# A change to a kernel

A Trainium2 kernel in Tile for eight cores. Each change is traced through the code before it is run; then its result is given, and at the end why.

## The reference

~~~python
import numpy as np
import jax
import jax.numpy as jnp
def _softmax(x, axis=-1):
    return jax.nn.softmax(x, axis=axis)
def _gelu(x):
    return jax.nn.gelu(x, approximate=True)
def _silu(x):
    return jax.nn.silu(x)
def _sigmoid(x):
    return jax.nn.sigmoid(x)
def _layernorm(x, axis=-1, eps=1e-05):
    m = jnp.mean(x, axis=axis, keepdims=True)
    v = jnp.var(x, axis=axis, keepdims=True)
    return (x - m) / jnp.sqrt(v + eps)
def _scatter_add(tgt, idx, src, axis=0):
    return tgt.at[idx].add(src)
def _segment_sum(src, seg, n):
    return jax.ops.segment_sum(src, seg, n)
kernel_name = 'mk_rec_standalone_d1_rec_r8_39ea29'
def setup_float32(seed: int=0):
    np.random.seed(seed)
    _w = jnp.asarray
    def _rec_inputs():
        import jax
        import jax.numpy as jnp
        _rk = jax.random.key(0)
        r_features = jax.random.uniform(jax.random.fold_in(_rk, 1), (512, 2, 5128), jnp.float32, 0.0, 1)
        r_stm = 0.00782532 + 1.00527 * jax.random.normal(jax.random.fold_in(_rk, 2), (512, 2, 1), jnp.float32)
        return (r_features, r_stm)
    r_features, r_stm = _rec_inputs()
    def _L0_rec_setup():
        import jax, jax.numpy as jnp
        import numpy as np
        B, P, NUM_FEATURES, M = (512, 2, 5128, 512)
        key = jax.random.key(0)
        ks = jax.random.split(key, 8)
        return {'features': jax.random.uniform(ks[0], (B, P, NUM_FEATURES), dtype=jnp.float32), 'stm': jax.random.normal(ks[1], (B, P, 1), dtype=jnp.float32), 'W_ft': jax.random.normal(ks[2], (M, NUM_FEATURES), dtype=jnp.float32) * 0.01, 'b_ft': jax.random.normal(ks[3], (M,), dtype=jnp.float32) * 0.01, 'W1': jax.random.normal(ks[4], (32, 2 * M), dtype=jnp.float32) * 0.05, 'b1': jax.random.normal(ks[5], (32,), dtype=jnp.float32) * 0.05, 'W2': jax.random.normal(ks[6], (1, 32), dtype=jnp.float32) * 0.1, 'b2': jax.random.normal(ks[7], (1,), dtype=jnp.float32) * 0.1}
    _L0_rec_all = _L0_rec_setup()
    _L0_rec_in = {k: v for k, v in _L0_rec_all.items() if k in ('W_ft', 'b_ft', 'W1', 'b1', 'W2', 'b2')}
    del _L0_rec_all
    return {'r_features': r_features, 'r_stm': r_stm, 'L0_rec_W_ft': _L0_rec_in['W_ft'], 'L0_rec_b_ft': _L0_rec_in['b_ft'], 'L0_rec_W1': _L0_rec_in['W1'], 'L0_rec_b1': _L0_rec_in['b1'], 'L0_rec_W2': _L0_rec_in['W2'], 'L0_rec_b2': _L0_rec_in['b2']}
def reference_float32(r_features, r_stm, L0_rec_W_ft, L0_rec_b_ft, L0_rec_W1, L0_rec_b1, L0_rec_W2, L0_rec_b2):
    import jax
    import jax.numpy as jnp
    def _L0_rec_ref(features, stm, W_ft, b_ft, W1, b1, W2, b2):
        import jax, jax.numpy as jnp
        import numpy as np
        B, P, NUM_FEATURES, M = (512, 2, 5128, 512)
        w = jnp.einsum('bpf,mf->bpm', features, W_ft) + b_ft
        accumulator = stm * w
        l1_x = jnp.clip(accumulator, 0.0, 1.0).reshape(features.shape[0], -1)
        l2_x = jnp.clip(l1_x @ W1.T + b1, 0.0, 1.0)
        return l2_x @ W2.T + b2
    y = _L0_rec_ref(r_features, r_stm, L0_rec_W_ft, L0_rec_b_ft, L0_rec_W1, L0_rec_b1, L0_rec_W2, L0_rec_b2)
    return y
_drawn_inputs = setup_float32
def setup_float32(seed=0):
    import zlib
    import numpy as np
    out = dict(_drawn_inputs(seed))
    spreads = {}
    factors = {'L0_rec_b_ft': 2.8}
    for name, (base, spread) in spreads.items():
        noise = np.random.default_rng([zlib.crc32(name.encode()), seed]).standard_normal(out[name].shape)
        drawn = base * np.exp(spread * noise) if base else spread * noise
        out[name] = jnp.asarray(drawn.astype(out[name].dtype))
    for name, factor in factors.items():
        out[name] = (out[name] * factor).astype(out[name].dtype)
    return out
def setup_inputs():
    return {k: jnp.asarray(v).astype(jnp.bfloat16) for k, v in setup_float32(0).items()}
def reference(**inputs):
    out = reference_float32(**{k: v.astype(jnp.float32) for k, v in inputs.items()})
    return jax.tree.map(lambda v: v.astype(jnp.bfloat16), out)
~~~

## The kernel

This version passes the check below.

~~~python
from concourse import bass, mybir
from concourse.libnrt import (
    PhysicalAddress,
    get_dma_mask_from_physical,
    logical_to_physical_core_id,
)
from concourse.masks import make_identity
CHIP = 8
NODE = 128
AX = ("core_a", "core_b", "hbm")
KT = 5
FS = 641
PAIRS = [("A", 6), ("B", 4), ("C", 2)]
STEP = {2 * _j + _s: (_n, _q, _s) for _j, (_n, _q) in enumerate(PAIRS) for _s in range(2)}
STEP |= {6 + _h: ("s", 1, _h) for _h in range(2)}
QW, QO = 256, 96
LEAD = (0, 0, 0, QO)
def input_shard_spec():
    return {
        "L0_rec_W_ft": (None, AX),
        "r_stm": (AX, None, None),
    }
def _mask(src, dst, n):
    free = get_dma_mask_from_physical(src, dst)
    eng = [e for e in range(16) if free >> e & 1][:n]
    return sum(1 << e for e in eng), len(eng)
def kernel(tc, ins, outs):
    nc = tc.nc
    bf = mybir.dt.bfloat16
    f32 = mybir.dt.float32
    A = mybir.AluOpType
    ET = mybir.EngineType
    F = mybir.ActivationFunctionType
    X, W = ins["r_features"], ins["L0_rec_W_ft"]
    Xr = X[:, :, :].rearrange("b p f -> (b p) f")
    out = outs[0]
    with (
        tc.sbuf_pool(name="s", bufs=1) as pool,
        tc.psum_pool(name="ring", bufs=4) as ring,
        tc.psum_pool(name="pone", bufs=1) as pone,
    ):
        wn = [pool.tile([128, FS], bf, name=f"wn{mb}") for mb in range(4)]
        xn = pool.tile([128, 640], bf, name="xn")
        xa = pool.tile([128, 4, QO + QW], bf, name="xa")
        xp = {n: pool.tile([128, j, QO + QW], bf, name=f"xp{n}") for n, j in (("B0", 4), ("B1", 4), ("C", 8))}
        xb = pool.tile([128, 4, QO + QW], bf, name="xb")
        xo = pool.tile([128, 640], bf, name="xo")
        wt = pool.tile([128, KT, 512], bf, name="wt")
        xt = [pool.tile([128, KT, 128], bf, name=f"xt{i}") for i in range(8)]
        part = [pool.tile([128, 512], bf, name=f"part{s}") for s in range(6)]
        part += [pool.tile([128, 256], bf, name=f"part6{h}") for h in range(2)]
        recv = {f"{n}{j}": pool.tile([128, 512], bf, name=f"recv{n}{j}") for n, _ in PAIRS for j in range(2)}
        recv |= {f"s{h}": pool.tile([128, 256], bf, name=f"recvs{h}") for h in range(2)}
        sums = {n: pool.tile([128, 512], bf, name=f"sum{n}") for n in ("A", "B", "AB", "AC", "all")}
        ident = pool.tile([128, 128], bf, name="ident")
        diag = pool.tile([128, 128], bf, name="diag")
        junk = pool.tile([128, 512], bf, name="junk")
        xlt = pool.tile([9, 128], bf, name="xlt")
        stm_b = pool.tile([9, 128], bf, name="stm_b")
        xl9 = pool.tile([128, 128], bf, name="xl9")
        wl9 = pool.tile([128, 512], bf, name="wl9")
        wlr = pool.tile([1, 512], bf, name="wlr")
        stm_c = pool.tile([128, 1], bf, name="stm_c")
        stm_f = pool.tile([128, 1], f32, name="stm_f")
        w1n = pool.tile([128, 8, 32], bf, name="w1n")
        w1t = pool.tile([128, 8, 32], bf, name="w1t")
        b1r = pool.tile([1, 32], bf, name="b1r")
        b2r = pool.tile([64, 1], bf, name="b2r")
        w1s = pool.tile([128, 8, 32], bf, name="w1s")
        w2c = pool.tile([128, 32], bf, name="w2c")
        drop = pool.tile([64, 32], f32, name="drop")
        drops = pool.tile([64, 1], f32, name="drops")
        top = pool.tile([64, 33], f32, name="top")
        rise = [pool.tile([1, 33], bf, name=f"rise{j}") for j in range(2)]
        ones = pool.tile([1, 64], bf, name="ones")
        warm = pool.tile([1, 64], bf, name="warm")
        l1 = [pool.tile([128, 128], bf, name=f"l1{h}") for h in range(4)]
        l2w = pool.tile([64, 33], f32, name="l2w")
        res = pool.tile([64, 1], bf, name="res")
        gat = nc.dram_tensor("gat", [8, 64], bf)
        bank = [pone.tile([128, 512], f32, name=f"bank{h}") for h in range(4)]
        red = [t[:, 0:128] for t in bank]
        with tc.manual_schedule(engines={ET.PE, ET.DVE, ET.Activation, ET.SP, ET.Pool}):
            make_identity(nc, ident[:])
            nc.vector.memset(junk[:], 0.0)
            nc.vector.memset(ones[:], 1.0)
            nc.vector.memset(wl9[:], 0.0)
            def xor(p, s):
                return (p | s) - (p & s)
            def quarters(dst, row, n, qs=range(4), eng=nc.sync, p=None):
                for i in qs:
                    eng.dma_start(
                        out=dst[32 * i : 32 * i + 32, :, QO - LEAD[i] : QO - LEAD[i] + QW],
                        in_=Xr[bass.ds(row(p), n), bass.ds(p * FS + 160 * i - LEAD[i], QW)].rearrange(
                            "(j b) c -> b j c", b=32
                        ),
                    )
            def row(i):
                _, q, s = STEP[i]
                return (lambda p: xor(p, 1) * 128) if i == 6 else (lambda p: (6 - (p & 6) if q == 6 else xor(p & 6, q)) * 128 + 128 * s)
            pidp = nc.gpsimd.partition_id()
            quarters(xa, row(1), 128, [3], nc.gpsimd, pidp)
            quarters(xp["B0"], row(2), 128, range(2, 4), nc.gpsimd, pidp)
            quarters(xp["B1"], row(3), 128, range(2, 4), nc.gpsimd, pidp)
            quarters(xp["C"], row(4), 256, range(2, 4), nc.gpsimd, pidp)
            stm = ins["r_stm"][:, :, :].rearrange("b p o -> (b p o)")
            with tc.collective(
                replica_groups=[list(range(8))],
                shared_outs=[r[:] for r in recv.values()] + [gat[:], wl9[0:8, :]],
                sems=6,
            ) as cc:
                nc.vector.memset(xlt[:], 1.0)
                def load_w(mb, eng):
                    eng.dma_start(out=wn[mb][:], in_=W[128 * mb : 128 * mb + 128, :])
                load_w(0, nc.sync)
                load_w(1, nc.scalar)
                load_w(2, nc.scalar)
                nc.scalar.dma_start(out=stm_c[:], in_=stm.unsqueeze(1))
                pid = nc.sync.partition_id()
                f0 = pid * FS
                nc.sync.dma_start(out=xn[:], in_=Xr[bass.ds(row(0)(pid), 128), bass.ds(f0, 640)])
                nc.vector.memset(xl9[:], 0.0)
                nc.scalar.copy(warm[:], ones[:])
                nc.vector.memset(wn[3][:, 0:512], 0.0)
                load_w(3, nc.scalar)
                quarters(xa, row(1), 128, range(3), p=pid)
                quarters(xp["B0"], row(2), 128, range(2), p=pid)
                quarters(xp["B1"], row(3), 128, range(2), p=pid)
                quarters(xp["C"], row(4), 256, range(2), p=pid)
                quarters(xb, row(6), 128, p=pid)
                nc.sync.dma_start(out=xo[:], in_=Xr[bass.ds(pid * 128, 128), bass.ds(f0, 640)])
                nc.sync.dma_start(out=stm_b[:], in_=stm.unsqueeze(0).to_broadcast([9, 128]))
                nc.sync.dma_start(
                    out=xlt[0:8, :], in_=Xr[bass.ds(pid * 128, 128), 640 : 8 * FS : FS].rearrange("n r -> r n")
                )
                w1v = ins["L0_rec_W1"][:, :].rearrange("n (c i a) -> i n c a", i=4, a=32)
                nc.gpsimd.dma_start(out=wlr[:], in_=W[:, 640:641].rearrange("m o -> o m"))
                nc.gpsimd.dma_start(out=wl9[8:9, :], in_=ins["L0_rec_b_ft"][:].unsqueeze(0))
                for i in range(4):
                    nc.sync.dma_start(out=w1n[32 * i : 32 * i + 32], in_=w1v[i])
                nc.sync.dma_start(out=w2c[:], in_=ins["L0_rec_W2"][:, :].to_broadcast([128, 32]))
                nc.sync.dma_start(out=b1r[:], in_=ins["L0_rec_b1"][:].unsqueeze(0))
                for h in range(2):
                    nc.sync.dma_start(
                        out=b2r[32 * h : 32 * h + 32], in_=ins["L0_rec_b2"][:].unsqueeze(0).to_broadcast([32, 1])
                    )
                idle = ring.tile([128, 512], f32, name="acc")
                for w in (512, 512, 512, 512, 128):
                    nc.tensor.matmul(idle[:, 0:w], lhsT=junk[:, 0:128], rhs=junk[:, 0:w], start=True, stop=True)
                def transposes(src, dst, spec):
                    v = src[:, 0:640].rearrange("p (c k) -> p k c", k=KT)
                    for t, ks, copy in spec:
                        t = t[:].bitcast(bf)[:, 0 : 128 * len(ks)].rearrange("p (k c) -> p k c", c=128)
                        for k in ks:
                            nc.tensor.transpose(t[:, k - ks[0], :], v[:, k], ident[:])
                        copy(dst[:, ks[0] : ks[-1] + 1, :], t)
                def wcols(mb):
                    return wt[:, :, 128 * mb : 128 * mb + 128]
                def dve_xpose(dst, src):
                    v = src[:, :, QO : QO + 160].rearrange("p j (a k) -> p k j a", k=KT)
                    for k in range(KT):
                        nc.vector.transpose(dst[:, k, :], v[:, k])
                def acc():
                    return ring.tile([128, 512], f32, name="acc")
                def mm(a, i, lo=0, hi=512):
                    for k in range(KT):
                        nc.tensor.matmul(a, lhsT=xt[i][:, k, :], rhs=wt[:, k, lo:hi], start=k == 0, stop=k == KT - 1)
                def into_red(src, lo, dg, mb, last=False):
                    nc.tensor.matmul(
                        red[mb], lhsT=src[:, lo : lo + 128], rhs=dg, start=False, stop=last, skip_group_check=True
                    )
                sem = {n: cc.sems[j] for n, j in zip(recv, (0, 0, 1, 1, 2, 3, 4, 3))}
                cnt = {}
                def send(steps):
                    for arm in tc.SwitchCoreId([ET.Pool], n=2 * NODE):
                        par = arm.node_id_4 & 1
                        rank = arm.logical % CHIP
                        base = arm.logical % NODE - rank
                        src = arm.pa.phys % NODE
                        for i in steps:
                            if i == 3:
                                cc.remote_dma_broadcast_einops(
                                    wl9[0:8, :], wlr[:], remote_sem=sem["A0"], repeat="R p f -> S (R p) f"
                                )
                            n, q, s = STEP[i]
                            if n == "s":
                                to, slot = rank ^ 1, f"s{s}"
                            else:
                                to, slot = ((rank & 6) ^ q) + s, f"{n}{rank & 1}"
                            dst = logical_to_physical_core_id(base + to, par, trn_type="TRN2")
                            pa = PhysicalAddress.from_phys(dst)
                            mask, cnt[slot] = _mask(src, dst, 8 if q & 4 else 16)
                            cc.remote_dma(
                                recv[slot][:], part[i][:], remote_sem=sem[slot],
                                pid=pa.pnc, routing_id=pa.rid, dma_engine_mask=mask,
                            )
                def arrived(*names, more=0, also=()):
                    cc.wait_inc(
                        sem[names[0]], more + sum(cnt[n] for n in names), acquire=[recv[n][:] for n in names] + list(also)
                    )
                def add(dst, x, y):
                    nc.vector.tensor_tensor(dst[:], x[:], y[:], op=A.add)
                vcopy, scopy = nc.vector.tensor_copy, nc.scalar.copy
                lo, hi, full = range(0, 2), range(2, 5), range(0, 5)
                transposes(wn[0], wcols(0), [(bank[0], full, vcopy)])
                transposes(wn[1], wcols(1), [(bank[1], full, scopy)])
                transposes(wn[2], wcols(2), [(bank[2], full, vcopy)])
                transposes(xn, xt[0], [(bank[3], lo, scopy), (bank[0], hi, vcopy)])
                transposes(wn[3], wcols(3), [(bank[1], lo, scopy), (bank[2], hi, vcopy)])
                dve_xpose(xt[1], xa[:])
                a = acc()
                for h in range(2):
                    mm(a[:, 256 * h : 256 * h + 256], 0, 256 * h, 256 * h + 256)
                nc.scalar.copy(part[0][:], a[:])
                dve_xpose(xt[2], xp["B0"][:])
                dve_xpose(xt[3], xp["B1"][:])
                for i in range(1, 4):
                    if i == 3:
                        nc.scalar.copy(stm_f[:], stm_c[:])
                        nc.scalar.activation(diag[:], ident[:], F.Copy, scale=stm_f[:, 0:1])
                    a = acc()
                    mm(a[:], i)
                    nc.scalar.copy(part[i][:], a[:])
                for s in range(2):
                    dve_xpose(xt[4 + s], xp["C"][:, 4 * s : 4 * s + 4, :])
                dve_xpose(xt[6], xb[:])
                for i in range(4, 6):
                    a = acc()
                    mm(a[:], i)
                    nc.scalar.copy(part[i][:], a[:])
                v = xo[:].rearrange("p (c k) -> p k c", k=KT)
                for k in range(KT):
                    t = bank[k // 4][:, 128 * (k % 4) : 128 * (k % 4) + 128]
                    nc.tensor.matmul(t, lhsT=v[:, k], rhs=diag[:], start=True, stop=True)
                scopy(xt[7][:, 0:4, :], bank[0][:].rearrange("p (k c) -> p k c", c=128))
                for h in range(2):
                    a = acc()
                    mm(a[:, 0:256], 6, 256 * h, 256 * h + 256)
                    nc.scalar.copy(part[6 + h][:], a[:, 0:256])
                    if h == 0:
                        scopy(xt[7][:, 4, :], bank[1][:, 0:128])
                nc.scalar.activation(top[:, 0:32], w2c[0:64], F.Abs)
                nc.scalar.activation(drop[:], w2c[0:64], F.Relu, scale=-1.0, accum_out=drops[:])
                nc.scalar.activation(top[:, 32:33], drops[:], F.Identity, bias=b2r[:, 0:1], scale=-1.0)
                nc.scalar.activation(rise[1][:, 0:32], w2c[0:1], F.Relu, scale=-1.0)
                send(range(8))
                arrived("A0", "A1", more=16, also=[wl9[0:8, :]])
                arrived("B0", "B1")
                for n in ("C0", "s0"):
                    arrived(n)
                arrived("C1", "s1")
                add(sums["A"], recv["A0"], recv["A1"])
                nc.vector.tensor_tensor(xl9[0:9, :], xlt[:], stm_b[:], op=A.mult)
                add(sums["B"], recv["B0"], recv["B1"])
                add(sums["AB"], sums["A"], sums["B"])
                nc.vector.transpose(w1t[:].rearrange("p c n -> p (c n)"), w1n[:].rearrange("p c n -> p (c n)"))
                nc.gpsimd.tensor_tensor(w1s[:], w1t[:], w2c[:].unsqueeze(1).to_broadcast([128, 8, 32]), op=A.mult)
                nc.gpsimd.memset(rise[0][:, 32:33], 3e38)
                nc.gpsimd.memset(rise[1][:, 32:33], 0.0)
                nc.gpsimd.tensor_tensor(rise[0][:, 0:32], b1r[:], w2c[0:1], op=A.mult)
                for t in part[4:]:
                    nc.gpsimd.memset(t[0:1, 0:1], 0.0)
                cols = [slice(256 * h, 256 * h + 256) for h in range(2)]
                for c in cols:
                    nc.vector.tensor_tensor(sums["AC"][:, c], sums["AB"][:, c], recv["C0"][:, c], op=A.add)
                for h, c in enumerate(cols):
                    nc.vector.tensor_tensor(sums["all"][:, c], sums["AC"][:, c], recv[f"s{h}"][:], op=A.add)
                ps2 = acc()[0:64, 0:33]
                def own(mb, ks):
                    for k in ks:
                        nc.tensor.matmul(
                            red[mb], lhsT=wt[:, k, 128 * mb : 128 * mb + 128], rhs=xt[7][:, k, :],
                            start=k == 0, stop=False, skip_group_check=True,
                        )
                def received(mb):
                    into_red(recv["C1"], 128 * mb, diag[:], mb)
                    into_red(sums["all"], 128 * mb, diag[:], mb, True)
                    nc.vector.tensor_scalar(l1[mb][:], red[mb], 0.0, 1.0, op0=A.max, op1=A.min)
                def layer1(mb):
                    for p in range(2):
                        nc.tensor.matmul(
                            ps2[:, 0:32], lhsT=l1[mb][:, p::2], rhs=w1s[:, 4 * p + mb, :],
                            start=False, stop=(mb == 3 and p == 1), skip_group_check=True,
                        )
                for mb in range(3):
                    own(mb, full)
                for mb in range(3):
                    into_red(wl9, 128 * mb, xl9[:], mb)
                own(3, range(0, 3))
                for mb in range(3):
                    received(mb)
                own(3, range(3, 5))
                into_red(wl9, 384, xl9[:], 3)
                received(3)
                for j in range(2):
                    nc.tensor.matmul(ps2, lhsT=ones[:], rhs=rise[j][:], start=j == 0, stop=False, skip_group_check=True)
                for mb in range(4):
                    layer1(mb)
                with nc.allow_low_precision("one rounding of a sum in f32"):
                    nc.vector.scalar_tensor_tensor(
                        l2w[:], ps2, 0.0, top[:], op0=A.max, op1=A.min, accum_out=res[:]
                    )
                for arm in tc.SwitchCoreId([ET.Pool], n=2 * NODE):
                    par = arm.node_id_4 & 1
                    rank = arm.logical % CHIP
                    base = arm.logical % NODE - rank
                    dst = logical_to_physical_core_id(base, par, trn_type="TRN2")
                    pa = PhysicalAddress.from_phys(dst)
                    mask, _ = _mask(arm.pa.phys % NODE, dst, 8)
                    cc.remote_dma(
                        gat[rank : rank + 1, :].rearrange("o n -> n o"), res[:], remote_sem=cc.sems[5],
                        pid=pa.pnc, routing_id=pa.rid, dma_engine_mask=mask,
                    )
                for arm in tc.SwitchCoreId([ET.Pool], n=2 * NODE):
                    if arm.logical % CHIP == 0:
                        cc.wait_inc(cc.sems[5], 64, acquire=[gat[:]])
        with tc.If(pid == 0):
            nc.sync.dma_start(out=out[:, :].rearrange("(r n) o -> r (n o)", r=8), in_=gat[:, :])
~~~

## The check

Each version is built for the chip and then run in the instruction-level simulator with its race detector on. The run must end, and the outputs must be finite and agree with the reference within bounds. A version can fail by a data race, a semaphore race, a deadlock, NaN or inf, wrong values, a read of memory that it has not written, or a refusal by the build. The simulator fills memory that was never written with NaN and refuses most reads of bytes that still belong to an earlier tile. Tile gives a tile its slot at its first write; tiles of one tag take their slots in the order in which the code first writes them, while other ready work may be reordered; a deadlock over slots is found when the kernel is built. The race detector takes semaphore waits and drains, with what follows from them, as order. Queue order serves between TensorE's matmuls and transposes, except in the row-tile case below; on another engine it does not order a compute instruction's write after an earlier compute instruction's read, whatever the distance. It also counts as data races, when nothing orders them, two engines on one PSUM bank and 32-partition quadrant, reads included; two matmuls from different row tiles of one tiling mode into one bank and quadrant; and two Pool instructions in which different Q7 cores both read or both write the same 16 partitions, the cores being counted from each operand's start partition. A wait on an engine's compute instruction covers its earlier compute instructions. Most reads of SBUF or PSUM bytes last written under another tensor's name are refused, padding included.

## Change 1, to the kernel above

~~~diff
--- before.py
+++ after.py
@@ -285,12 +285,12 @@
                 for mb in range(3):
                     own(mb, full)
                 for mb in range(3):
-                    into_red(wl9, 128 * mb, xl9[:], mb)
+                    into_red(wl9[32*mb:32*mb+32], 128 * mb, xl9[32*mb:32*mb+32], mb)
                 own(3, range(0, 3))
                 for mb in range(3):
                     received(mb)
                 own(3, range(3, 5))
-                into_red(wl9, 384, xl9[:], 3)
+                into_red(wl9[96:128], 384, xl9[96:128], 3)
                 received(3)
                 for j in range(2):
                     nc.tensor.matmul(ps2, lhsT=ones[:], rhs=rise[j][:], start=j == 0, stop=False, skip_group_check=True)
~~~

### Trace

1. Hunks, in order.
 - First hunk: in the `for mb in range(3)` loop, the operands of `into_red` go from all 128 partitions of `wl9`/`xl9` to partitions 32·mb..32·mb+31. Outputs are still `red[0..2]`, that is banks `bank0..2`, columns 0:128.
 - Second hunk: the call for `red[3]` uses partitions 96..127 of both.
 - No semaphore, pool tag, tile or size is touched.

2. Shapes and legality. `into_red` takes `src[:, lo : lo + 128]`.
 - mb=0: lhsT `wl9[0:32, 0:128]`, rhs `xl9[0:32, :]`.
 - mb=1: `wl9[32:64, 128:256]`, `xl9[32:64]`.
 - mb=2: `wl9[64:96, 256:384]`, `xl9[64:96]`.
 - mb=3: `wl9[96:128, 384:512]`, `xl9[96:128]`.
 Each is a K=32, M=128, N=128 matmul with equal start partitions for both operands. The Trainium skill (TensorE page) allows row tile positions 0/32/64/96, matching the operands' start. Both operands are bf16 in SBUF and the output is fp32 in PSUM. An AP sliced again is ordinary, as `dve_xpose` slices the view `xa[:]`. No illegal operand shows.

3. Do row tiles collide in one PSUM bank? The 32-row matmuls are row tile 0 into `bank0`, 32 into `bank1`, 64 into `bank2` and 96 into `bank3`. Each bank gets exactly one 32-row matmul. Its neighbours in that bank, `own` and `received`, use K=128 (`wt[:, k, ...]`, `recv["C1"]`, `sums["all"]`), which span all rows and are another tiling mode. The stated conflict is two different row tiles of one mode in one bank and quadrant. That pairing never occurs, since the four row tiles go to four banks.

4. Accumulation bits. `own(mb, full)` starts with `start=k == 0`, which clears and then sets the bits of bank mb, columns 0:128, all quadrants. The changed matmul has `start=False` and writes M=128 outputs, so it adds. For bank 3, `own(3, range(0, 3))` starts the group, `own(3, range(3, 5))` continues and the changed matmul adds. Nothing is overwritten.

5. Are the newly selected rows written, and ordered? `nc.vector.memset(wl9[:], 0.0)` and `nc.vector.memset(xl9[:], 0.0)` cover all 128 partitions under those names. No NaN or unwritten read arises. The reads are subsets of the earlier ones, so each writer remains a tracked one. The wait `arrived("A0", "A1", more=16, also=[wl9[0:8, :]])` still precedes the mb=0 read of rows 0..31.

6. What do these rows hold? Writers of `wl9` after the memset are:
 - `cc.remote_dma_broadcast_einops(wl9[0:8, :], wlr[:], ...)`: rows 0..7, each core's 641st weight column;
 - `nc.gpsimd.dma_start(out=wl9[8:9, :], in_=ins["L0_rec_b_ft"]...)`: row 8, the bias.
 The writer of `xl9` after its memset is `nc.vector.tensor_tensor(xl9[0:9, :], xlt[:], stm_b[:], op=A.mult)`: rows 0..8.
 Is there any copy of rows 0..8 to 32.., 64.. or 96..? No printed line writes there. So:
 - mb=0: rows 0..8 are real and 9..31 are zero, so the sum equals the old one;
 - mb=1: rows 32..63 are zero on both sides, and the matmul adds 0;
 - mb=2: rows 64..95 are zero, adds 0;
 - mb=3: rows 96..127 are zero, adds 0.
 Hidden units 128..511 therefore lose stm·(b_ft + the eight products of features 640, 1281, ..., 5127). No other matmul brings them in: the main path covers 640 of 641 columns per core, and `b_ft` is read nowhere else.

7. Is the loss large enough? `b_ft` has deviation 0.01·2.8 = 0.028. The eight columns give about 0.01·sqrt(8/3) ≈ 0.016. Together that is about 0.032, against a full w deviation of about 0.01·sqrt(5128/3) ≈ 0.41, so about 8% on three quarters of the units. With about 384 active units and W1 at 0.05, layer-1 pre-activations move by about 0.05·sqrt(384)·0.032 ≈ 0.03. With W2 at 0.1 and around 16 unclipped units, the output moves by about 0.012. Against outputs of a few tenths that is several percent, well above one bf16 rounding (0.4% at most). The bounds are not printed, so a lenient check remains a small possibility.

8. Remaining places. `received`, `layer1` and the gather are unchanged. All values stay finite: zeros times zeros, then the clips. Waits and increments are unchanged, so no hang arises.

9. Weighing. The legality, row-tile and unwritten-read suspicions close. The certain fault, on every schedule, is that mb=1..3 multiply zero rows and drop the bias and the remainder columns. The forecast is finite but wrong output.

Verdict before the run: it gives wrong values (chance of passing: 5 in 100).

### Result

The version gave wrong values.

~~~text
AssertionError: relative error 7.498687e-02 > 2e-2
assert 0.07498686947314312 < 0.02
~~~

## Trying a fix

Step 6 found it: mb=1..3 multiply zero rows. The message's 0.07498686947314312 against 0.02 matches step 7's several percent. A repair can supply rows 0..8 of `wl9` and `xl9` at 32, 64 and 96, after arrival; Vector, already waiting on `recv["A0"]`, can write them.

~~~diff
--- before.py
+++ after.py
@@ -251,5 +251,8 @@
                 arrived("C1", "s1")
                 add(sums["A"], recv["A0"], recv["A1"])
-                nc.vector.tensor_tensor(xl9[0:9, :], xlt[:], stm_b[:], op=A.mult)
+                for g in range(0, 128, 32):
+                    nc.vector.tensor_tensor(xl9[g : g + 9, :], xlt[:], stm_b[:], op=A.mult)
+                    if g:
+                        nc.vector.tensor_copy(wl9[g : g + 9, :], wl9[0:9, :])
                 add(sums["B"], recv["B0"], recv["B1"])
                 add(sums["AB"], sums["A"], sums["B"])
~~~

Each row tile then multiplies the same nine products as the full matmul did, and its other rows stay zero. The copies read rows covered by the A0 wait and the bias DMA, before any TensorE read of them. No semaphore count or tile size changes. The new risk is an output that starts in another quadrant than the inputs; its start is a multiple of 32 and both inputs of the product start at partition 0, so refusal is unlikely. Chance of passing: 91 in 100.

The patched version passed the check.

The run confirms that with rows 0 to 8 repeated at 32, 64 and 96 the values agree; it was not run on a chip. The patch cures the fault and keeps all four 32-row matmuls. It adds three products and three copies on Vector. The copies would also serve on Activation, if they stand after the line `arrived("A0", "A1", more=16, also=[wl9[0:8, :]])` and before the `into_red` calls that read the copied rows, since a read of `wl9[0:8, :]` that stands before that line does not wait for the count that it declares; no run tested that arrangement.

## Why change 1 failed

The deciding rule comes from the code with the Trainium skill's TensorE page: a matmul computes `lhsT.T @ rhs`, so partitions left out of both operands add nothing. Before the change, `into_red(wl9, 128 * mb, xl9[:], mb)` took all 128 partitions, so every block met rows 0 to 8. A chip would be harmed too, since it would multiply the same zeros (not run).

The trace in hindsight. The first forecast was right, and step 6 decided it by listing the writers of both tiles. Step 7's sizes recompute, though its output estimate rested on guessed counts of active and unclipped units. It left the bounds open; the message settles them, with an error about 3.7 times the limit. The row-tile doubt of step 3 closes from the code, one 32-row matmul per bank, and the patched version passed with those row tiles in place.

To carry over. When a matmul's operands are cut to part of their partitions, list which rows are written with real data after the memset, and check that the cuts that accumulate into one output together still contain all of them; where only zeroed rows are multiplied instead, the values are finite and wrong.
